# A change to a kernel

A Trainium2 kernel in raw Bass. Each change is traced through the code before it is run; then its result is given, and at the end why.

## The inputs

From the reference program:

~~~python
kernel_name = 'mk_seq_preln_d1_jaxref_r8_125019'
_drawn_inputs = setup_inputs
def setup_inputs(seed: int=0):
    np.random.seed(seed)
    _w = jnp.asarray
    def _L0_attn_setup():
        import jax, jax.numpy as jnp
        import numpy as np
        B, S, HID = (1, 256, 512)
        NH, NKV = (32, 8)
        HD = HID // NH
        GROUPS = NH // NKV
        ROPE_THETA = 10000.0
        def _rope_cos_sin(seq_len, head_dim, dtype=jnp.float32):
            inv_freq = 1.0 / ROPE_THETA ** (jnp.arange(0, head_dim, 2, dtype=jnp.float32) / head_dim)
            t = jnp.arange(seq_len, dtype=jnp.float32)
            freqs = jnp.outer(t, inv_freq)
            emb = jnp.concatenate([freqs, freqs], axis=-1)
            return (jnp.cos(emb).astype(dtype), jnp.sin(emb).astype(dtype))
        def _rotate_half(x):
            x1, x2 = jnp.split(x, 2, axis=-1)
            return jnp.concatenate([-x2, x1], axis=-1)
        def _apply_rope(x, cos, sin):
            return x * cos[None, None] + _rotate_half(x) * sin[None, None]
        key = jax.random.key(seed)
        k1, k2, k3, k4, k5 = jax.random.split(key, 5)
        return {'hidden_states': jax.random.normal(k1, (B, S, HID), jnp.float32), 'Wq': jax.random.normal(k2, (NH * HD, HID), jnp.float32) * 0.02, 'Wk': jax.random.normal(k3, (NKV * HD, HID), jnp.float32) * 0.02, 'Wv': jax.random.normal(k4, (NKV * HD, HID), jnp.float32) * 0.02, 'Wo': jax.random.normal(k5, (HID, NH * HD), jnp.float32) * 0.02}
    _L0_attn_in = _L0_attn_setup()
    def _L0_ffn_setup():
        import jax, jax.numpy as jnp
        import numpy as np
        HIDDEN = 512
        INTER = 1376
        key = jax.random.key(seed)
        k0, k1, k2, k3 = jax.random.split(key, 4)
        scale_h = 1.0 / np.sqrt(HIDDEN)
        scale_i = 1.0 / np.sqrt(INTER)
        return {'x': jax.random.normal(k0, (4, 32, HIDDEN), dtype=jnp.float32), 'w_gate': jax.random.normal(k1, (INTER, HIDDEN), dtype=jnp.float32) * scale_h, 'w_up': jax.random.normal(k2, (INTER, HIDDEN), dtype=jnp.float32) * scale_h, 'w_down': jax.random.normal(k3, (HIDDEN, INTER), dtype=jnp.float32) * scale_i}
    _L0_ffn_in = _L0_ffn_setup()
    _d = {'L0_attn_hidden_states': _L0_attn_in['hidden_states'], 'L0_attn_Wq': _L0_attn_in['Wq'], 'L0_attn_Wk': _L0_attn_in['Wk'], 'L0_attn_Wv': _L0_attn_in['Wv'], 'L0_attn_Wo': _L0_attn_in['Wo'], 'L0_ffn_w_gate': _L0_ffn_in['w_gate'], 'L0_ffn_w_up': _L0_ffn_in['w_up'], 'L0_ffn_w_down': _L0_ffn_in['w_down']}
    _x0 = _d['L0_attn_hidden_states']
    _d['L0_attn_hidden_states'] = jax.random.normal(jax.random.fold_in(jax.random.key(seed), 1), (2, 1024, 512), dtype=_x0.dtype)
    del _x0
    return _d
def setup_inputs(seed=0):
    import zlib
    import numpy as np
    out = dict(_drawn_inputs(seed))
    spreads = {}
    factors = {'L0_attn_Wq': 8.0, 'L0_attn_Wk': 8.0, 'L0_attn_Wv': 2.691, 'L0_attn_Wo': 2.788}
    for name, (base, spread) in spreads.items():
        noise = np.random.default_rng([zlib.crc32(name.encode()), seed]).standard_normal(out[name].shape)
        drawn = base * np.exp(spread * noise) if base else spread * noise
        out[name] = jnp.asarray(drawn.astype(out[name].dtype))
    for name, factor in factors.items():
        out[name] = (out[name] * factor).astype(out[name].dtype)
    return out
~~~

## The kernel

This version passes the check below. Parts that the changes do not touch are left out, as marked.

~~~python
from contextlib import ExitStack
import concourse.bass as bass
from concourse import mybir
ALU = mybir.AluOpType
ACT = mybir.ActivationFunctionType
F32 = mybir.dt.float32
F32R = mybir.dt.float32r
BF16 = mybir.dt.bfloat16
P = 128
HID = 512
KT = HID // P
BATCH, SEQ = 2, 1024
TOK = BATCH * SEQ
# ... lines 14 to 16 left out
HD = HID // NH
GH = NH // NKV
QROWS, KROWS = NH * HD, NKV * HD
QK = QROWS + KROWS
QKV = QK + KROWS
# ... lines 22 to 24 left out
STACK = 6 * HD
STACKM = STACK + PARTS
INTER = 1376
IT = -(-INTER // P)
# ... lines 29 to 31 left out
def wait(engine, sem, value):
    if not (isinstance(value, int) and value <= 0):
        engine.wait_ge(sem, value)
# ... lines 35 to 42 left out
    engine.affine_select(out=tensor[:, :], in_=tensor[:, :], compare_op=ALU.not_equal, fill=1.0, base=0,
                         pattern=[[-1, P]], channel_multiplier=1).then_inc(sem, 1)
# ... lines 45 to 56 left out
def phase_a(nc, x, wqkv_t, cos_t, sin_t, q_parts, k_parts, v_all):
    with ExitStack() as ctx:
        def sb(name, shape, dt):
            return ctx.enter_context(nc.sbuf_tensor(name, shape, dt))
        def ps(name, shape):
            return ctx.enter_context(nc.psum_tensor(name, shape, F32))
        def sem(name):
            return ctx.enter_context(nc.semaphore(name))
        w_raw = sb("a_w_raw", [P, KT, QKV], F32)
        w_hi = sb("a_w_hi", [P, KT, QKV], F32R)
        w_lo = sb("a_w_lo", [P, KT, QKV], F32R)
# ... lines 68 to 76 left out
        xn = sb("a_xn", [P, 2, HID], F32)
        xn_hi = sb("a_xn_hi", [P, 2, HID], F32R)
        xn_lo = sb("a_xn_lo", [P, 2, HID], F32R)
# ... lines 80 to 93 left out
        w_hi_ready = sem("a_w_hi_ready")
        w_lo_ready = sem("a_w_lo_ready")
# ... lines 96 to 101 left out
        xn_hi_done = sem("a_xn_hi_done")
        passed = sem("a_passed")
        xn_lo_done = sem("a_xn_lo_done")
# ... lines 105 to 114 left out
        block = ctx.enter_context(nc.Block())
        def tok(t):
            return bass.ds(t * P, P)
        def store(engine, b):
            for done in (part0_done, part1_done, part2_done):
                engine.wait_ge(done, ST * (b + 1))
            for m in range(PARTS):
                at = bass.ds(b * SEQ, SEQ)
                engine.dma_start(q_parts[m, b * QROWS:(b + 1) * QROWS, :].rearrange("(c p) t -> p c t", p=P),
                                 parts[:, m, 0:QROWS // P, at]).then_inc(parts_out, 16)
                engine.dma_start(k_parts[m, b * KROWS:(b + 1) * KROWS, :],
                                 parts[:, m, QROWS // P, at]).then_inc(parts_out, 16)
        @block.sync
        def _(sp):
            sp.dma_start(x_in[:, 0, :], x[0:P, :]).then_inc(x_loaded[0], 16)
            sp.dma_start(x_in[:, 1, :], x[P:2 * P, :]).then_inc(x_loaded[1], 16)
            sp.dma_start(w_raw[:, :, :], wqkv_t.rearrange("(k p) n -> p k n", p=P)).then_inc(weights_in, 16)
            for b in range(BATCH):
                sp.dma_start(cos[:, b * ST:(b + 1) * ST, :], cos_t.rearrange("(t p) d -> p t d", p=P)).then_inc(tables_in, 16)
                sp.dma_start(sin[:, b * ST:(b + 1) * ST, :], sin_t.rearrange("(t p) d -> p t d", p=P)).then_inc(tables_in, 16)
            def load(t, s):
                sp.wait_ge(xn_done, t - 1)
                sp.dma_start(x_in[:, s, :], x[tok(t), :]).then_inc(x_loaded[s], 16)
            with sp.Fori(1, TT // 2) as pair:
                load(2 * pair, 0)
                load(2 * pair + 1, 1)
            store(sp, 1)
            sp.wait_ge(parts_out, 16 * 2 * PARTS * BATCH)
        @block.gpsimd
        def _(pool):
            identity(pool, pool_const, ident, 0)
            pool.memset(eps[:, :], EPS).then_inc(pool_const, 1)
            pool.memset(v_all[:, :, :, :], 1.0).then_inc(ones_set, 1)
            def add(t, s):
                pool.wait_ge(cos_done, t + 1)
                pool.wait_ge(sin_done, 2 * t + 2)
                wait(pool, rt_done, t - 1)
                pool.tensor_tensor(roped[:, s, :], by_cos[:, s, :], by_sin[:, s, :], ALU.add).then_inc(roped_done, 1)
            def last_part(t, s):
                pool.wait_ge(part1_done, t + 1)
                pool.tensor_tensor(parts[:, 2, :, tok(t)], rest[:, s, :].rearrange("p (c t) -> p c t", c=QKT),
                                   parts[:, 1, :, tok(t)], ALU.subtract).then_inc(part2_done, 1)
            def step(t, s):
                if exists(t - 2):
                    last_part(t - 2, s)
                if exists(t):
                    add(t, s)
            over_tiles(pool, step)
        @block.scalar
        def _(act):
# ... lines 165 to 168 left out
            def hi(t, s):
                act.wait_ge(xt_done, t + 1)
                wait(act, qkv_done, t - 1)
                act.activation(xn_hi[:, s, :], xt_ps[:, s, :], ACT.Copy).then_inc(xn_hi_done, 1)
            def values(t, s):
                act.wait_ge(sin_done, 2 * t + 2)
                src = qkv_ps[:, s, QK:QKV].rearrange("p (g d) -> p g d", d=HD)
# ... lines 176 to 208 left out
        def _(dve):
# ... lines 210 to 226 left out
            def lo(t, s):
# ... lines 228 to 230 left out
            def rotate(t, s):
# ... lines 232 to 240 left out
                for a, b in ((0, half), (half, 0)):
                    dve.tensor_tensor(to[:, :, a:a + half], heads[:, :, b:b + half],
                                      sin[:, bass.ds(t, 1), a:a + half].to_broadcast([P, n, half]),
                                      ALU.mult).then_inc(sin_done, 1)
            def remainder(t, s):
# ... lines 246 to 248 left out
                dve.tensor_tensor(rest[:, s, :].rearrange("p (c t) -> p c t", c=QKT),
                                  rt_ps[:, 0:QK].rearrange("p (c t) -> p c t", c=QKT),
                                  parts[:, 0, :, tok(t)], ALU.subtract).then_inc(rest_done, 1)
            def step(t, s):
# ... lines 253 to 257 left out
                if isinstance(t, int) and t == -2:
                    for k in range(KT):
                        dve.wait_ge(w_hi_ready, k + 1)
                        dve.tensor_tensor(w_lo[:, k, :], w_raw[:, k, :], w_hi[:, k, :].bitcast(F32),
                                          ALU.subtract).then_inc(w_lo_ready, 1)
# ... lines 263 to 269 left out
        def _(pe):
            def x_transposes(t, s):
                pe.wait_ge(xn_done, t + 1)
                wait(pe, xn_lo_done, t - 1)
                for k in range(KT):
                    mm = pe.transpose(xt_ps[:, s, k * P:(k + 1) * P], xn[:, s, k * P:(k + 1) * P], ident[:, :])
                mm.then_inc(xt_done, 1)
            def products(t, s):
                pe.wait_ge(xn_hi_done, t + 1)
                pe.wait_ge(xn_lo_done, t + 1)
# ... lines 280 to 282 left out
                for c0, c1 in ((0, QROWS), (QROWS, QKV)):
                    n = 0
                    for k in range(KT):
                        for a, w in ((xn_hi, w_hi), (xn_hi, w_lo), (xn_lo, w_hi)):
                            mm = pe.matmul(qkv_ps[:, s, c0:c1], a[:, s, k * P:(k + 1) * P], w[:, k, c0:c1],
                                           start=(n == 0), stop=(n == 3 * KT - 1))
                            n += 1
                mm.then_inc(qkv_done, 1)
            def r_transposes(t, s):
                pe.wait_ge(roped_done, t + 1)
                wait(pe, rest_done, t)
                for c in range(QKT):
                    mm = pe.transpose(rt_ps[:, c * P:(c + 1) * P], roped[:, s, c * P:(c + 1) * P], ident[:, :])
                mm.then_inc(rt_done, 1)
            def step(t, s):
# ... lines 298 to 301 left out
                if exists(t):
                    if isinstance(t, int) and t == 0:
                        pe.wait_ge(w_lo_ready, KT)
# ... lines 305 to 307 left out
def phase_b(nc, q_parts, k_parts, v_all, o_rows):
# ... lines 309 to 317 left out
    ERING = 3
# ... lines 319 to 366 left out
    with ExitStack() as ctx:
        def sb(name, shape, dt):
            return ctx.enter_context(nc.sbuf_tensor(name, shape, dt))
        def ps(name, shape, dt=F32):
            return ctx.enter_context(nc.psum_tensor(name, shape, dt))
        def sem(name):
            return ctx.enter_context(nc.semaphore(name))
# ... lines 374 to 397 left out
        turned = sem("b_turned")
# ... lines 399 to 407 left out
        block = ctx.enter_context(nc.Block())
# ... lines 409 to 411 left out
        def _(sp):
            def load(g):
                done = stack_in[g.slot]
                rows = 0
                for m in range(PARTS):
                    copies = PARTS - m
                    for r in range(copies):
                        sp.dma_start(q_stack[g.slot][rows + r * HD:rows + (r + 1) * HD, :, :],
                                     q_parts[m, bass.ds(g.n * GH * HD, GH * HD), :].rearrange("(h d) t -> d h t", d=HD)
                                     ).then_inc(done, 16)
                        sp.dma_start(k_stack[g.slot][rows + r * HD:rows + (r + 1) * HD, :],
                                     k_parts[r, bass.ds(g.n * HD, HD), :]).then_inc(done, 16)
                    rows += copies * HD
                sp.dma_start(v_here[g.slot][:, :, :], v_all[:, bass.ds(g.n, 1), :, :].rearrange("p a j d -> p (a j) d")
                             ).then_inc(done, 16)
            def neg_rows(g):
                sp.wait_ge(turn_copied, g.n + 1)
                for m in range(PARTS):
                    sp.dma_start(q_stack[g.slot][STACK + m:STACK + m + 1, :, :].rearrange("m h (i t) -> m (h i) t", t=P),
                                 neg_max_t[m * UNITS:(m + 1) * UNITS, :]).then_inc(neg_in, 16)
            def store(g, hf):
                sp.wait_ge(o_copied, 2 * g.n + hf + 1)
                sp.dma_start(o_rows[bass.ds(g.n, 1), :, hf * HALF:(hf + 1) * HALF].rearrange("a p t -> (a p) t"),
                             o_sb[:, hf, :]).then_inc(o_stored[hf], 16)
            def step(g):
                if g.has(2):
                    wait(sp, pv_done, NC * g.n)
                    load(g.next(2))
                if not (isinstance(g.n, int) and g.n == 0):
                    store(g.next(-1), 1)
                store(g, 0)
                if g.has(1):
                    neg_rows(g.next(1))
            load(At(0, 0))
            load(At(0, 1))
            neg_rows(At(0, 0))
            over_groups(sp, step)
            store(At(0, NG - 1), 1)
            sp.wait_ge(o_stored[0], 16 * NG)
            sp.wait_ge(o_stored[1], 16 * NG)
        @block.gpsimd
        def _(pool):
# ... lines 454 to 465 left out
            def split(g):
                mx, rs, ng = maxima[:, g.slot, :], max_rest, neg_max
                base = SPLIT * g.n
                pool.wait_ge(max_read, UNITS * (g.n + 1))
                wait_apart(pool, turned, g.n, pool_passed)
                pool.tensor_scalar(ng[:, 0, :], mx, -1.0, None, ALU.mult).then_inc(neg_done, 1)
                wait_apart(pool, neg_done, base + 1, pool_passed)
                pool.tensor_tensor(rs[:, 0, :], mx, ng[:, 0, :], ALU.add).then_inc(neg_done, 1)
                wait_apart(pool, neg_done, base + 2, pool_passed)
                pool.tensor_scalar(ng[:, 1, :], rs[:, 0, :], -1.0, None, ALU.mult).then_inc(neg_done, 1)
                wait_apart(pool, neg_done, base + 3, pool_passed)
                pool.tensor_tensor(rs[:, 1, :], rs[:, 0, :], ng[:, 1, :], ALU.add).then_inc(neg_done, 1)
                wait_apart(pool, neg_done, base + 4, pool_passed)
                pool.tensor_scalar(ng[:, 2, :], rs[:, 1, :], -1.0, None, ALU.mult).then_inc(neg_done, 1)
# ... lines 480 to 484 left out
        @block.scalar
        def _(act):
            def copy_turn(g):
                act.wait_ge(turned, g.n + 1)
                wait(act, neg_in, 16 * PARTS * g.n)
                act.activation(neg_max_t[:, :], turn_ps, ACT.Copy).then_inc(turn_copied, 1)
            def copy_o(g, hf):
                act.wait_ge(pv_done, NC * g.n + (NC if hf else ST // 2))
                wait(act, o_stored[hf], 16 * g.n)
                act.activation(o_sb[:, hf, :], o_ps[:, :], ACT.Copy).then_inc(o_copied, 1)
            def step(g):
                for c in range(NC):
# ... lines 497 to 506 left out
                    if c == 1 and not (isinstance(g.n, int) and g.n == 0):
# ... lines 508 to 513 left out
        @block.vector
        def _(dve):
            dve.wait_ge(mask_set, 2)
            def unit(g, u):
                i, h = unit_of(u)
                w = P * (i + 1)
                b0 = HALF * banks_of(u)[0]
                dve.wait_ge(scores_max, UNITS * g.n + u + 1)
                wait_apart(dve, max_read, UNITS * g.n + u - 3, dve_passed)
                dve.tensor_tensor_reduce(masked[:, u % 4, 0:w], max_ps[:, b0:b0 + w], mask[:, SEQ - w:], 1.0, NEG,
                                         ALU.add, ALU.max, maxima[:, g.slot, h * ST + i:h * ST + i + 1]).then_inc(max_read, 1)
            for u in range(UNITS):
                unit(At(0, 0), u)
            for u in range(AHEAD):
                unit(At(0, 1), u)
            def step(g):
                for here in PLAN:
                    for kind, by, u in here:
                        if kind == "u" and g.has(by):
                            unit(g.next(by), u)
            over_groups(dve, step)
        @block.tensor
        def _(pe):
            def stacked(g):
                pe.wait_ge(stack_in[g.slot], 16 * LOADS * (g.turn + 1))
            def max_scores(g, u):
# ... lines 540 to 547 left out
                for k0 in range(0, w, HALF):
                    n = min(HALF, w - k0)
                    mm = pe.matmul(max_ps[:, b0 + k0:b0 + k0 + n], q_stack[g.slot][0:STACK, h, i * P:(i + 1) * P],
                                   k_stack[g.slot][0:STACK, k0:k0 + n], start=True, stop=True)
                mm.then_inc(scores_max, 1)
            def turn(g, after):
                pe.wait_ge(neg_done, SPLIT * (g.n + 1))
                if after is not None:
                    pe.wait_ge(max_read, UNITS * after.n + TURN - 1)
                pe.transpose(turn_ps, neg_max[:, :, :].rearrange("p m u -> p (m u)"), ident[:, :]).then_inc(turned, 1)
            def exp_scores(g, c, h):
# ... lines 559 to 564 left out
                mm = pe.matmul(exp_ps[:, i % ERING, 0:w], k_stack[g.slot][0:STACKM, j * P:(j + 1) * P],
                               q_stack[g.slot][0:STACKM, h, q0:q0 + w], start=True, stop=c not in DIAG)
                if c in DIAG:
                    mm = pe.matmul(exp_ps[:, i % ERING, 0:P], ident[:, :], future[:, :], start=False, stop=True)
                mm.then_inc(scores_exp, 1)
            def times_values(g, c):
# ... lines 571 to 576 left out
                for h in range(GH):
                    mm = pe.matmul(o_ps[h * 2 * HD:(h + 1) * 2 * HD, o0:o0 + w], v_here[g.slot][:, j, :],
                                   probs[:, c % PRING, h, 0:w], start=(j == 0), stop=(j == (hf + 1) * ST // 2 - 1),
                                   skip_group_check=True)
                mm.then_inc(pv_done, 1)
            def step(g):
                for c in range(NC):
# ... lines 584 to 592 left out
                    elif not (isinstance(g.n, int) and g.n == 0):
# ... lines 594 to 598 left out
                max_scores(At(0, 0), u)
            for u in range(TURN):
                max_scores(At(0, 1), u)
            turn(At(0, 0), At(0, 1))
            for u in range(TURN, AHEAD):
                max_scores(At(0, 1), u)
# ... lines 605 to 617 stand in the diff
            return ctx.enter_context(nc.sbuf_tensor(name, shape, dt))
        def ps(name, shape):
            return ctx.enter_context(nc.psum_tensor(name, shape, F32))
        def sem(name):
            return ctx.enter_context(nc.semaphore(name))
        w_raw = sb("c_w_raw", [P, KT, HID], F32)
# ... lines 624 to 629 stand in the diff
        rsum = sb("c_rsum", [P, 2, NH], F32)
        attn = sb("c_attn", [P, 2, HID], F32)
        attn_hi = sb("c_attn_hi", [P, 2, HID], F32R)
        attn_lo = sb("c_attn_lo", [P, 2, HID], F32R)
        x1_sb = sb("c_x1_sb", [P, 2, HID], F32)
        stats = sb("c_stats", [P, 2, 6], F32)
# ... lines 636 to 638 left out
        xn = sb("c_xn", [P, 2, HID], F32)
        xt_sb = sb("c_xt_sb", [P, 2, HID], F32)
        ot_ps = ps("c_ot_ps", [P, 2, 1024])
        at_ps = ps("c_at_ps", [P, HID])
        y_ps = ps("c_y_ps", [P, HID])
        xt_ps = ps("c_xt_ps", [P, HID])
# ... lines 645 to 650 left out
        w_hi_ready = sem("c_w_hi_ready")
        w_lo_ready = sem("c_w_lo_ready")
# ... lines 653 to 659 left out
        x1_done = sem("c_x1_done")
        stats_done = sem("c_stats_done")
        var_done = sem("c_var_done")
        std_done = sem("c_std_done")
        rstd_done = sem("c_rstd_done")
        xn_done = sem("c_xn_done")
# ... lines 666 to 672 stand in the diff
        def twice(s, t):
            return 16 * (t // 2 + 1) if isinstance(t, int) else 8 * (t - s) + 16
        @block.sync
        def _(sp):
            def load_o(t, s):
                wait(sp, ot_done, t - 1)
                if isinstance(t, int):
                    b, i = t // ST, t % ST
                    sp.dma_start(o_in[:, s, :, :], o_rows[b * NKV:(b + 1) * NKV, :, i * P:(i + 1) * P].rearrange("g p t -> p g t")
                                 ).then_inc(o_loaded[s], 16)
                else:
                    sp.dma_start(o_in[:, s, :, :], o_rows[bass.ds(t // ST * NKV, NKV), :, bass.ds(t % ST * P, P)].rearrange("g p t -> p g t")
                                 ).then_inc(o_loaded[s], 16)
            def load_x(t, s):
                wait(sp, x1_done, t - XRING + 1)
                sp.dma_start(x_in[:, bass.ds(t % XRING, 1), :].rearrange("p a n -> p (a n)"), x[tok(t), :]).then_inc(x_loaded[s], 16)
            def step(t, s):
                if exists(t + 2):
                    load_o(t + 2, s)
                    load_x(t + 2, s)
                if isinstance(t, int) and t == -1:
                    sp.dma_start(w_raw[:, :, :], wo_t.rearrange("(k p) n -> p k n", p=P)).then_inc(w_in, 16)
            over_tiles(sp, step)
            for s in range(2):
                sp.wait_ge(x1_stored[s], 8 * TT)
                sp.wait_ge(xt_stored[s], 8 * TT)
        @block.gpsimd
# ... lines 700 to 705 stand in the diff
            def hi(t, s):
                act.wait_ge(at_done, t + 1)
                wait(act, y_done, t - 1)
                act.activation(attn_hi[:, s, :], at_ps[:, :], ACT.Copy).then_inc(attn_hi_done, 1)
            def std_of(t, s):
                act.wait_ge(var_done, t + 1)
                wait(act, rstd_done, t - 1)
                act.activation(std[:, s, :], mean_var[:, s, 1:2], ACT.Sqrt, bias=eps[:, :]).then_inc(std_done, 1)
            def out(t, s):
                act.wait_ge(xt_done, t + 1)
                if isinstance(t, int):
# ... lines 717 to 719 left out
                act.activation(xt_sb[:, s, :], xt_ps[:, :], ACT.Copy).then_inc(xt_copied, 1)
            def store_x1(t, s):
                act.wait_ge(x1_done, t + 1)
                act.dma_start(x1[tok(t), :], x1_sb[:, s, :]).then_inc(x1_stored[s], 16)
            def store_xt(t, s):
                act.wait_ge(xt_copied, t + 1)
                act.dma_start(xn_t[:, tok(t)].rearrange("(k p) t -> p k t", p=P),
                              xt_sb[:, s, :].rearrange("p (k t) -> p k t", k=KT)).then_inc(xt_stored[s], 16)
            def step(t, s):
                if exists(t + 1):
                    hi(t + 1, 1 - s)
# ... lines 731 to 737 stand in the diff
                    std_of(t, s)
                    store_x1(t, s)
                if exists(t - 1):
                    store_xt(t - 1, 1 - s)
            over_tiles(act, step)
        @block.vector
        def _(dve):
            def divide(t, s):
# ... lines 746 to 748 left out
                rows = ot_ps[:, s, :].rearrange("p (h r) -> p h r", r=2 * HD)
                dve.reciprocal(rsum[:, s, :].unsqueeze(2), rows[:, :, HD:HD + 1]).then_inc(rsum_done, 1)
                dve.wait_ge(rsum_done, t + 1)
                dve.tensor_tensor(attn[:, s, :].rearrange("p (h d) -> p h d", d=HD), rows[:, :, 0:HD],
                                  rsum[:, s, :].unsqueeze(2).to_broadcast([P, NH, HD]), ALU.mult).then_inc(attn_done, 1)
            def lo(t, s):
                dve.wait_ge(attn_hi_done, t + 1)
                dve.tensor_tensor(attn_lo[:, s, :], at_ps[:, :], attn_hi[:, s, :].bitcast(F32),
                                  ALU.subtract).then_inc(attn_lo_done, 1)
            def residual(t, s):
                dve.wait_ge(y_done, t + 1)
                dve.wait_ge(x_loaded[s], twice(s, t))
                if isinstance(t, int):
# ... lines 762 to 765 left out
                dve.tensor_tensor(x1_sb[:, s, :], y_ps[:, :], x_in[:, bass.ds(t % XRING, 1), :].rearrange("p a n -> p (a n)"), ALU.add).then_inc(x1_done, 1)
# ... lines 767 to 771 left out
            def normalise(t, s):
# ... lines 773 to 776 left out
                dve.tensor_scalar(xn[:, s, :], x1_sb[:, s, :], mean_var[:, s, 0:1], rstd[:, s, :],
                                  ALU.subtract, ALU.mult).then_inc(xn_done, 1)
            def step(t, s):
                if exists(t + 2):
                    divide(t + 2, s)
                if exists(t + 1):
# ... lines 783 to 789 stand in the diff
            over_tiles(dve, step)
        @block.tensor
        def _(pe):
            def o_transposes(t, s):
                pe.wait_ge(o_loaded[s], twice(s, t))
                wait(pe, attn_done, t - 1)
                for g in range(NKV):
                    mm = pe.transpose(ot_ps[:, s, g * P:(g + 1) * P], o_in[:, s, g, :], ident[:, :])
                mm.then_inc(ot_done, 1)
            def a_transposes(t, s):
                pe.wait_ge(attn_done, t + 1)
                wait(pe, attn_lo_done, t)
                for k in range(KT):
                    mm = pe.transpose(at_ps[:, k * P:(k + 1) * P], attn[:, s, k * P:(k + 1) * P], ident[:, :])
                mm.then_inc(at_done, 1)
            def products(t, s):
# ... lines 806 to 808 left out
                for k in range(KT):
                    for a, w in ((attn_hi, w_hi), (attn_hi, w_lo), (attn_lo, w_hi)):
                        mm = pe.matmul(y_ps[:, :], a[:, s, k * P:(k + 1) * P], w[:, k, :],
                                       start=(n == 0), stop=(n == 3 * KT - 1))
                        n += 1
                mm.then_inc(y_done, 1)
            def x_transposes(t, s):
                pe.wait_ge(xn_done, t + 1)
                wait(pe, xt_copied, t)
                for k in range(KT):
                    mm = pe.transpose(xt_ps[:, k * P:(k + 1) * P], xn[:, s, k * P:(k + 1) * P], ident[:, :])
                mm.then_inc(xt_done, 1)
            def step(t, s):
# ... lines 822 to 824 left out
                    a_transposes(t + 1, 1 - s)
                if exists(t):
                    if isinstance(t, int) and t == 0:
                        pe.wait_ge(w_lo_ready, KT)
                    products(t, s)
                if exists(t - 1):
# ... lines 831 to 840 stand in the diff
        def sb(name, shape, dt):
            return ctx.enter_context(nc.sbuf_tensor(name, shape, dt))
        def ps(name, shape):
# ... lines 844 to 868 stand in the diff
        xn_lo_done = sem("d_xn_lo_done")
        g_done = sem("d_g_done")
        u_done = sem("d_u_done")
        gate_done = sem("d_gate_done")
        prod_done = sem("d_prod_done")
        h_hi_done = sem("d_h_hi_done")
# ... lines 875 to 1012 stand in the diff
                r = rows(i)
# ... lines 1014 to 1051 stand in the diff
    x1 = nc.dram_tensor("x1", [TOK, HID], F32, kind="Internal").ap()
    xn_t = nc.dram_tensor("xn_t", [HID, TOK], F32, kind="Internal").ap()
# ... lines 1054 to 1061 stand in the diff
    import concourse.bacc as bacc
    from concourse.bass_utils import run_bass_kernel_spmd
    inv_freq = (1.0 / np.float32(10000.0) ** (np.arange(0, HD, 2, dtype=np.float32) / np.float32(HD))).astype(np.float32)
    angle = np.outer(np.arange(SEQ, dtype=np.float32), inv_freq).astype(np.float32)
    cos_t = np.concatenate([np.cos(angle), np.cos(angle)], axis=1).astype(np.float32)
    sin_t = np.concatenate([-np.sin(angle), np.sin(angle)], axis=1).astype(np.float32)
    def turned(w):
        return np.ascontiguousarray(np.asarray(w).T)
    arrays = {
# ... lines 1071 to 1078 stand in the diff
    }
    nc = bacc.Bacc("TRN2", target_bir_lowering=False, num_devices=1)
    args = [nc.dram_tensor(f"in_{name}", a.shape, mybir.dt.from_np(a.dtype), kind="ExternalInput").ap()
            for name, a in arrays.items()]
    out = nc.dram_tensor("out_0", (TOK, HID), F32, kind="ExternalOutput").ap()
    transformer_layer(nc, *args, out)
    r = run_bass_kernel_spmd(nc, [{f"in_{name}": a for name, a in arrays.items()}], core_ids=[0])
    return r.results[0]["out_0"].reshape(BATCH, SEQ, HID)
~~~

## The check

Each version is built for the chip and then run in the instruction-level simulator with its race detector on. The run must end, and the outputs must be finite and agree with the reference within bounds. A version can fail by a data race, a semaphore race, a deadlock, NaN or inf, wrong values, a read of memory that it has not written, or a refusal by the build. The simulator fills memory that was never written with NaN and refuses most reads of bytes that still belong to an earlier tile.

## Change 1, to the kernel above

~~~diff
--- before.py
+++ after.py
@@ -605,13 +605,19 @@
             over_groups(pe, step)
             times_values(At(0, NG - 1), NC - 2)
             times_values(At(0, NG - 1), NC - 1)
-def split_weights(act, dve, k, raw, hi, lo, hi_ready, lo_ready):
-    if act is not None:
-        act.activation(hi, raw, ACT.Copy).then_inc(hi_ready, 1)
-    if dve is not None:
-        dve.wait_ge(hi_ready, k + 1)
-        dve.tensor_tensor(lo, raw, hi.bitcast(F32), ALU.subtract).then_inc(lo_ready, 1)
-def phase_c(nc, x, wo_t, o_rows, x1, xn_t):
+def split_weights(pool, pieces, loaded, hi_ready, lo_ready):
+    def load(k):
+        wait(pool, lo_ready, k - 1)
+        pool.dma_start(pieces[k][1], pieces[k][0]).then_inc(loaded[k % 2], 16)
+    load(0)
+    for k, (_, raw, hi, lo) in enumerate(pieces):
+        if k + 1 < len(pieces):
+            load(k + 1)
+        pool.wait_ge(loaded[k % 2], 16 * (k // 2 + 1))
+        pool.tensor_copy(hi, raw).then_inc(hi_ready, 1)
+        pool.wait_ge(hi_ready, k + 1)
+        pool.tensor_tensor(lo, raw, hi.bitcast(F32), ALU.subtract).then_inc(lo_ready, 1)
+def phase_c(nc, x, wo_t, o_rows, x1, xn_t, wgu_t, w_up):
     XRING = 4
     with ExitStack() as ctx:
         def sb(name, shape, dt):
@@ -624,6 +630,7 @@
         w_hi = sb("c_w_hi", [P, KT, HID], F32R)
         w_lo = sb("c_w_lo", [P, KT, HID], F32R)
         ident = sb("c_ident", [P, P], F32)
+        up_raw = sb("c_up_raw", [P, 2, INTER], F32)
         eps = sb("c_eps", [P, 1], F32)
         o_in = sb("c_o_in", [P, 2, NKV, P], F32)
         x_in = sb("c_x_in", [P, XRING, HID], F32)
@@ -666,7 +673,9 @@
         xt_done = sem("c_xt_done")
         xt_copied = sem("c_xt_copied")
         passed = sem("c_passed")
-        sp_passed = sem("c_sp_passed")
+        up_loaded = [sem(f"c_up_loaded{s}") for s in range(2)]
+        up_hi_ready = sem("c_up_hi_ready")
+        up_lo_ready = sem("c_up_lo_ready")
         block = ctx.enter_context(nc.Block())
         def tok(t):
             return bass.ds(t * P, P)
@@ -700,6 +709,9 @@
         def _(pool):
             identity(pool, pool_const, ident, 0)
             pool.memset(eps[:, :], EPS).then_inc(pool_const, 1)
+            up_hi, up_lo = w_up
+            split_weights(pool, [(wgu_t[k * P:(k + 1) * P, :], up_raw[:, k % 2, :], up_hi[:, k, :], up_lo[:, k, :])
+                                 for k in range(2 * KT)], up_loaded, up_hi_ready, up_lo_ready)
         @block.scalar
         def _(act):
             act.wait_ge(pool_const, 3)
@@ -731,7 +743,7 @@
                 if isinstance(t, int) and t == -1:
                     act.wait_ge(w_in, 16)
                     for k in range(KT):
-                        split_weights(act, None, k, w_raw[:, k, :], w_hi[:, k, :], None, w_hi_ready, None)
+                        act.activation(w_hi[:, k, :], w_raw[:, k, :], ACT.Copy).then_inc(w_hi_ready, 1)
                 if exists(t - 1):
                     out(t - 1, 1 - s)
                 if exists(t):
@@ -783,7 +795,9 @@
                     lo(t + 1, 1 - s)
                 if isinstance(t, int) and t == -1:
                     for k in range(KT):
-                        split_weights(None, dve, k, w_raw[:, k, :], w_hi[:, k, :], w_lo[:, k, :], w_hi_ready, w_lo_ready)
+                        dve.wait_ge(w_hi_ready, k + 1)
+                        dve.tensor_tensor(w_lo[:, k, :], w_raw[:, k, :], w_hi[:, k, :].bitcast(F32),
+                                          ALU.subtract).then_inc(w_lo_ready, 1)
                 if exists(t):
                     residual(t, s)
                     normalise(t, s)
@@ -831,10 +845,11 @@
                     x_transposes(t - 1, 1 - s)
             pe.wait_ge(pool_const, 2)
             over_tiles(pe, step)
-def phase_d(nc, wg_t, wu_t, wd_t, x1, xn_t, out):
+def phase_d(nc, w_up, wd_t, x1, xn_t, out):
     CT = 4
     CW = CT * P
     NCH = TT // CT
+    SPLIT_AT = 4
     def rows(i):
         return min(P, INTER - i * P)
     with ExitStack() as ctx:
@@ -844,25 +859,24 @@
             return ctx.enter_context(nc.psum_tensor(name, shape, F32))
         def sem(name):
             return ctx.enter_context(nc.semaphore(name))
-        w_raw = sb("d_w_raw", [P, 2, INTER], F32)
-        wg = [sb(f"d_wg_{n}", [P, KT, INTER], F32R) for n in ("hi", "lo")]
-        wu = [sb(f"d_wu_{n}", [P, KT, INTER], F32R) for n in ("hi", "lo")]
-        wd = [sb(f"d_wd_{n}", [P, IT, HID], F32R) for n in ("hi", "lo")]
-        xn = sb("d_xn", [P, 1, KT, CW], F32)
-        xn_hi = sb("d_xn_hi", [P, KT, CW], F32R)
-        xn_lo = sb("d_xn_lo", [P, KT, CW], F32R)
-        x1_in = sb("d_x1_in", [P, CT, HID], F32)
+        up_hi, up_lo = w_up
+        wd_raw = sb("d_wd_raw", [P, 2, HID], F32)
+        wd_hi = sb("d_wd_hi", [P, IT, HID], F32R)
+        wd_lo = sb("d_wd_lo", [P, IT, HID], F32R)
+        xn_hi = sb("d_xn_hi", [P, 2, KT, CW], F32R)
+        xn_raw = sb("d_xn_raw", [P, KT, CW], F32)
+        xn_lo = sb("d_xn_lo", [P, 2, KT, CW], F32R)
+        y_sb = sb("d_y_sb", [P, CT, HID], F32)
         gate = sb("d_gate", [P, 2, CW], F32)
-        prod = sb("d_prod", [P, 1, CW], F32)
+        prod = sb("d_prod", [P, CW], F32)
         h_hi = sb("d_h_hi", [P, 2, CW], F32R)
         h_lo = sb("d_h_lo", [P, 2, CW], F32R)
-        out_sb = sb("d_out_sb", [P, 2, HID], F32)
         g_ps = ps("d_g_ps", [P, 2, CW])
         u_ps = ps("d_u_ps", [P, 2, CW])
         y_ps = ps("d_y_ps", [P, CT, HID])
-        w_loaded = [sem(f"d_w_loaded{s}") for s in range(2)]
-        w_hi_ready = sem("d_w_hi_ready")
-        w_lo_ready = sem("d_w_lo_ready")
+        wd_loaded = [sem(f"d_wd_loaded{s}") for s in range(2)]
+        wd_hi_ready = sem("d_wd_hi_ready")
+        wd_lo_ready = sem("d_wd_lo_ready")
         xn_in = sem("d_xn_in")
         x1_loaded = sem("d_x1_loaded")
         xn_hi_done = sem("d_xn_hi_done")
@@ -875,138 +889,119 @@
         h_lo_done = sem("d_h_lo_done")
         y_step = sem("d_y_step")
         out_done = sem("d_out_done")
-        out_stored = [sem(f"d_out_stored{s}") for s in range(2)]
-        steps = []
-        for k in range(KT):
-            for w_dram, w in ((wg_t, wg), (wu_t, wu)):
-                steps.append((w_dram[k * P:(k + 1) * P, :], P, INTER, w[0][:, k, :], w[1][:, k, :]))
-        for i in range(0, IT - 1, 2):
-            steps.append((wd_t[i * P:(i + 2) * P, :].rearrange("(a p) n -> p a n", p=P), P, 2 * HID,
-                          wd[0][:, i:i + 2, :].rearrange("p a n -> p (a n)"), wd[1][:, i:i + 2, :].rearrange("p a n -> p (a n)")))
-        r = rows(IT - 1)
-        steps.append((wd_t[(IT - 1) * P:INTER, :], r, HID, wd[0][0:r, IT - 1, :], wd[1][0:r, IT - 1, :]))
-        W_GU = 2 * KT
+        out_stored = sem("d_out_stored")
         block = ctx.enter_context(nc.Block())
+        def over_chunks(engine, chunk):
+            chunk(0)
+            with engine.Fori(1, NCH - 1) as c:
+                chunk(c)
+            chunk(NCH - 1)
+        def is_first(c):
+            return isinstance(c, int) and c == 0
+        def has_next(c):
+            return not isinstance(c, int) or c + 1 < NCH
+        def slot(tensor, c, k):
+            if isinstance(c, int):
+                return tensor[:, c % 2, k, :]
+            return tensor[:, bass.ds(c % 2, 1), k, :].rearrange("p a t -> p (a t)")
+        def two_back(n, i):
+            return n if i == 0 and IT % 2 else n - 1
         @block.sync
         def _(sp):
-            def load_w(k):
-                src, r, n, _, _ = steps[k]
-                wait(sp, w_lo_ready, k - 1)
-                dst = w_raw[0:r, k % 2, 0:n]
-                if len(src.shape) == 3:
-                    dst = dst.rearrange("p (a n) -> p a n", a=2)
-                sp.dma_start(dst, src).then_inc(w_loaded[k % 2], 16)
             def load_xn(c):
                 wait(sp, xn_lo_done, KT * c)
-                sp.dma_start(xn[:, 0, :, :], xn_t[:, bass.ds(c * CW, CW)].rearrange("(k p) t -> p k t", p=P)).then_inc(xn_in, 16)
+                sp.dma_start(xn_raw[:, :, :], xn_t[:, bass.ds(c * CW, CW)].rearrange("(k p) t -> p k t", p=P)).then_inc(xn_in, 16)
             def load_x1(c):
-                wait(sp, out_done, CT * c)
-                sp.dma_start(x1_in[:, :, :], x1[bass.ds(c * CW, CW), :].rearrange("(a p) n -> p a n", p=P)).then_inc(x1_loaded, 16)
+                wait(sp, out_stored, 16 * CT * c)
+                sp.dma_start(y_sb[:, :, :], x1[bass.ds(c * CW, CW), :].rearrange("(a p) n -> p a n", p=P)).then_inc(x1_loaded, 16)
             def store(c):
                 for a in range(CT):
                     sp.wait_ge(out_done, CT * c + a + 1)
-                    sp.dma_start(out[bass.ds(c * CW + a * P, P), :], out_sb[:, a % 2, :]).then_inc(out_stored[a % 2], 16)
-            load_w(0)
-            load_w(1)
+                    sp.dma_start(out[bass.ds(c * CW + a * P, P), :], y_sb[:, a, :]).then_inc(out_stored, 16)
+            def chunk(c):
+                if has_next(c):
+                    load_xn(c + 1)
+                if not is_first(c):
+                    store(c - 1)
+                load_x1(c)
             load_xn(0)
-            for k in range(2, len(steps)):
-                load_w(k)
-            load_x1(0)
-            load_xn(1)
-            with sp.Fori(0, NCH - 2) as c:
-                store(c)
-                load_x1(c + 1)
-                load_xn(c + 2)
-            store(NCH - 2)
-            load_x1(NCH - 1)
+            over_chunks(sp, chunk)
             store(NCH - 1)
-            sp.wait_ge(out_stored[0], 16 * NCH * CT // 2)
-            sp.wait_ge(out_stored[1], 16 * NCH * CT // 2)
+            sp.wait_ge(out_stored, 16 * CT * NCH)
+        @block.gpsimd
+        def _(pool):
+            split_weights(pool, [(wd_t[i * P:i * P + rows(i), :], wd_raw[0:rows(i), i % 2, :],
+                                  wd_hi[0:rows(i), i, :], wd_lo[0:rows(i), i, :]) for i in range(IT)],
+                          wd_loaded, wd_hi_ready, wd_lo_ready)
         @block.scalar
         def _(act):
-            def weight(k):
-                src, r, n, hi, _ = steps[k]
-                act.wait_ge(w_loaded[k % 2], 16 * (k // 2 + 1))
-                act.activation(hi, w_raw[0:r, k % 2, 0:n], ACT.Copy).then_inc(w_hi_ready, 1)
-            def split_xn(c):
+            def split_xn(c, k):
                 act.wait_ge(xn_in, 16 * (c + 1))
-                wait(act, u_done, IT * c)
-                for k in range(KT):
-                    act.activation(xn_hi[:, k, :], xn[:, 0, k, :], ACT.Copy).then_inc(xn_hi_done, 1)
+                wait(act, u_done, IT * (c - 1))
+                act.activation(slot(xn_hi, c, k), xn_raw[:, k, :], ACT.Copy).then_inc(xn_hi_done, 1)
             def silu(c, i):
                 n = IT * c + i
                 r = rows(i)
                 act.wait_ge(g_done, n + 1)
-                wait(act, prod_done, n - 1)
+                wait(act, prod_done, two_back(n, i))
                 act.activation(gate[0:r, i % 2, :], g_ps[0:r, i % 2, :], ACT.Silu).then_inc(gate_done, 1)
             def hi(c, i):
                 n = IT * c + i
                 r = rows(i)
                 act.wait_ge(prod_done, n + 1)
-                wait(act, y_step, n - 1)
-                act.activation(h_hi[0:r, i % 2, :], prod[0:r, 0, :], ACT.Copy).then_inc(h_hi_done, 1)
-            for k in range(W_GU):
-                weight(k)
-            split_xn(0)
-            for k in range(W_GU, len(steps)):
-                weight(k)
+                wait(act, y_step, two_back(n, i))
+                act.activation(h_hi[0:r, i % 2, :], prod[0:r, :], ACT.Copy).then_inc(h_hi_done, 1)
             def chunk(c):
                 for i in range(IT):
                     silu(c, i)
                     if i >= 1:
                         hi(c, i - 1)
-                hi(c, IT - 1)
-            chunk(0)
-            with act.Fori(1, NCH) as c:
-                split_xn(c)
-                chunk(c)
+                    elif not is_first(c):
+                        hi(c - 1, IT - 1)
+                    if has_next(c) and 0 <= i - SPLIT_AT < KT:
+                        split_xn(c + 1, i - SPLIT_AT)
+            for k in range(KT):
+                split_xn(0, k)
+            over_chunks(act, chunk)
+            hi(NCH - 1, IT - 1)
         @block.vector
         def _(dve):
-            def weight(k):
-                src, r, n, hi, lo = steps[k]
-                split_weights(None, dve, k, w_raw[0:r, k % 2, 0:n], hi, lo, w_hi_ready, w_lo_ready)
-            def split_xn(c):
-                for k in range(KT):
-                    dve.wait_ge(xn_hi_done, KT * c + k + 1)
-                    dve.tensor_tensor(xn_lo[:, k, :], xn[:, 0, k, :], xn_hi[:, k, :].bitcast(F32),
-                                      ALU.subtract).then_inc(xn_lo_done, 1)
+            def split_xn(c, k):
+                dve.wait_ge(xn_hi_done, KT * c + k + 1)
+                wait(dve, u_done, IT * (c - 1))
+                dve.tensor_tensor(slot(xn_lo, c, k), xn_raw[:, k, :], slot(xn_hi, c, k).bitcast(F32),
+                                  ALU.subtract).then_inc(xn_lo_done, 1)
             def product(c, i):
                 n = IT * c + i
                 r = rows(i)
                 dve.wait_ge(gate_done, n + 1)
                 dve.wait_ge(u_done, n + 1)
                 wait(dve, h_lo_done, n)
-                dve.tensor_tensor(prod[0:r, 0, :], u_ps[0:r, i % 2, :], gate[0:r, i % 2, :], ALU.mult).then_inc(prod_done, 1)
+                dve.tensor_tensor(prod[0:r, :], u_ps[0:r, i % 2, :], gate[0:r, i % 2, :], ALU.mult).then_inc(prod_done, 1)
             def lo(c, i):
                 n = IT * c + i
                 r = rows(i)
                 dve.wait_ge(h_hi_done, n + 1)
-                dve.tensor_tensor(h_lo[0:r, i % 2, :], prod[0:r, 0, :], h_hi[0:r, i % 2, :].bitcast(F32),
+                wait(dve, y_step, two_back(n, i))
+                dve.tensor_tensor(h_lo[0:r, i % 2, :], prod[0:r, :], h_hi[0:r, i % 2, :].bitcast(F32),
                                   ALU.subtract).then_inc(h_lo_done, 1)
             def add(c):
                 dve.wait_ge(x1_loaded, 16 * (c + 1))
                 dve.wait_ge(y_step, IT * (c + 1))
                 for a in range(CT):
-                    if isinstance(c, int):
-                        wait(dve, out_stored[a % 2], 16 * (c * CT // 2 + a // 2))
-                    else:
-                        dve.wait_ge(out_stored[a % 2], 16 * (c * (CT // 2) + a // 2))
-                    dve.tensor_tensor(out_sb[:, a % 2, :], y_ps[:, a, :], x1_in[:, a, :], ALU.add).then_inc(out_done, 1)
-            for k in range(W_GU):
-                weight(k)
-            split_xn(0)
-            for k in range(W_GU, len(steps)):
-                weight(k)
+                    dve.tensor_tensor(y_sb[:, a, :], y_ps[:, a, :], y_sb[:, a, :], ALU.add).then_inc(out_done, 1)
             def chunk(c):
                 for i in range(IT):
                     product(c, i)
+                    if i == 0 and not is_first(c):
+                        add(c - 1)
                     lo(c, i)
-            chunk(0)
-            add(0)
-            with dve.Fori(1, NCH) as c:
-                split_xn(c)
-                chunk(c)
-                add(c)
+                    if has_next(c) and 0 <= i - SPLIT_AT < KT:
+                        split_xn(c + 1, i - SPLIT_AT)
+            for k in range(KT):
+                split_xn(0, k)
+            over_chunks(dve, chunk)
+            add(NCH - 1)
         @block.tensor
         def _(pe):
             def up(c, i, w, bank, done):
@@ -1014,38 +1009,37 @@
                 n = 0
                 for k in range(KT):
                     cols = slice(i * P, i * P + r)
-                    for a, b in ((w[0], xn_hi), (w[0], xn_lo), (w[1], xn_hi)):
-                        mm = pe.matmul(bank[0:r, i % 2, :], a[:, k, cols], b[:, k, :], start=(n == 0), stop=(n == 3 * KT - 1))
+                    if i == 0:
+                        pe.wait_ge(xn_lo_done, KT * c + k + 1)
+                    for a, b in ((up_hi, xn_hi), (up_hi, xn_lo), (up_lo, xn_hi)):
+                        mm = pe.matmul(bank[0:r, i % 2, :], a[:, KT * w + k, cols], slot(b, c, k), start=(n == 0), stop=(n == 3 * KT - 1))
                         n += 1
                 mm.then_inc(done, 1)
             def down(c, i):
                 r = rows(i)
                 pe.wait_ge(h_lo_done, IT * c + i + 1)
+                if is_first(c) or i == IT - 1:
+                    pe.wait_ge(wd_lo_ready, i + 1)
                 if i == 0:
                     wait(pe, out_done, CT * c)
                 for a in range(CT):
                     toks = slice(a * P, (a + 1) * P)
-                    for n, (h, w) in enumerate(((h_hi, wd[0]), (h_hi, wd[1]), (h_lo, wd[0]))):
+                    for n, (h, w) in enumerate(((h_hi, wd_hi), (h_hi, wd_lo), (h_lo, wd_hi))):
                         mm = pe.matmul(y_ps[:, a, :], h[0:r, i % 2, toks], w[0:r, i, :],
                                        start=(i == 0 and n == 0), stop=(i == IT - 1 and n == 2))
                 mm.then_inc(y_step, 1)
-            def chunk(c, first=False):
-                pe.wait_ge(xn_lo_done, KT * (c + 1))
+            def chunk(c):
                 for i in range(IT):
-                    n = IT * c + i
-                    wait(pe, prod_done, n - 1)
-                    up(c, i, wg, g_ps, g_done)
-                    up(c, i, wu, u_ps, u_done)
+                    wait(pe, prod_done, two_back(IT * c + i, i))
+                    up(c, i, 0, g_ps, g_done)
+                    up(c, i, 1, u_ps, u_done)
                     if i >= 1:
-                        if first and i == 1:
-                            pe.wait_ge(w_lo_ready, len(steps))
                         down(c, i - 1)
-                down(c, IT - 1)
-            pe.wait_ge(w_lo_ready, W_GU)
-            chunk(0, True)
-            with pe.Fori(1, NCH) as c:
-                chunk(c)
-def transformer_layer(nc, x, wqkv_t, wo_t, wg_t, wu_t, wd_t, cos_t, sin_t, out):
+                    elif not is_first(c):
+                        down(c - 1, IT - 1)
+            over_chunks(pe, chunk)
+            down(NCH - 1, IT - 1)
+def transformer_layer(nc, x, wqkv_t, wo_t, wgu_t, wd_t, cos_t, sin_t, out):
     q_parts = nc.dram_tensor("q_parts", [PARTS, BATCH * QROWS, SEQ], BF16, kind="Internal").ap()
     k_parts = nc.dram_tensor("k_parts", [PARTS, BATCH * KROWS, SEQ], BF16, kind="Internal").ap()
     o_rows = nc.dram_tensor("o_rows", [NG, P, SEQ], F32, kind="Internal").ap()
@@ -1054,8 +1048,9 @@
     with nc.sbuf_tensor("v_all", [P, NG, ST, 2 * HD], F32) as v_all:
         phase_a(nc, x, wqkv_t, cos_t, sin_t, q_parts, k_parts, v_all)
         phase_b(nc, q_parts, k_parts, v_all, o_rows)
-    phase_c(nc, x, wo_t, o_rows, x1, xn_t)
-    phase_d(nc, wg_t, wu_t, wd_t, x1, xn_t, out)
+    with nc.sbuf_tensor("up_hi", [P, 2 * KT, INTER], F32R) as up_hi, nc.sbuf_tensor("up_lo", [P, 2 * KT, INTER], F32R) as up_lo:
+        phase_c(nc, x, wo_t, o_rows, x1, xn_t, wgu_t, (up_hi, up_lo))
+        phase_d(nc, (up_hi, up_lo), wd_t, x1, xn_t, out)
 def kernel(L0_attn_hidden_states, L0_attn_Wq, L0_attn_Wk, L0_attn_Wv, L0_attn_Wo, L0_ffn_w_gate, L0_ffn_w_up,
            L0_ffn_w_down):
     import numpy as np
@@ -1071,8 +1066,7 @@
         "x": np.ascontiguousarray(np.asarray(L0_attn_hidden_states).reshape(TOK, HID)),
         "wqkv_t": turned(np.concatenate([np.asarray(L0_attn_Wq), np.asarray(L0_attn_Wk), np.asarray(L0_attn_Wv)], axis=0)),
         "wo_t": turned(L0_attn_Wo),
-        "wg_t": turned(L0_ffn_w_gate),
-        "wu_t": turned(L0_ffn_w_up),
+        "wgu_t": np.concatenate([turned(L0_ffn_w_gate), turned(L0_ffn_w_up)], axis=0),
         "wd_t": turned(L0_ffn_w_down),
         "cos_t": cos_t,
         "sin_t": sin_t,
~~~

### Trace

1. Hunks in order.
 - `split_weights` becomes a GpSimd routine: DMA, hi, lo, with a two-slot ring and `loaded`, `hi_ready`, `lo_ready`.
 - `phase_c` gains `up_raw` and three semaphore names, drops `sp_passed`, adds a Pool split of eight gate/up pieces, and inlines its own w_hi/w_lo split on ScalarE and VectorE.
 - `phase_d` takes resident `up_hi`/`up_lo`. It gets `wd_raw`, `wd_hi`, `wd_lo`, double `xn_hi`/`xn_lo`, single `xn_raw`, and `y_sb` for both x1 and the output.
 - Chunk loops become `over_chunks`, with the tail of a chunk moved into the next; waits use `two_back`.
 - `transformer_layer` and `kernel` pass one `wgu_t`.

2. Space. INTER = 1376, IT = 11 (ten of 128 rows, then 96), TT = 16, NCH = 4. In phase d, per partition: up pair 2 x 44032 = 88064; wd_raw 4096; wd pair 45056; xn_hi and xn_lo 32768; xn_raw 8192; y_sb 8192; gate 4096; prod 2048; h pair 8192. The sum is 200704. The Trainium skill gives about 208 KiB usable, so about 12,000 remain. Phase c carries 88064 plus roughly 77 KB and is smaller. PSUM in phase d is 2 + 2 + 4 banks, eight exactly.

3. `wgu_t`. The concatenation gives [1024, 1376]; pieces k = 0..3 are gate, 4..7 are up. `a[:, KT * w + k, cols]` with w = 0 feeds `g_ps` and w = 1 feeds `u_ps`. The argument order x, wqkv, wo, wgu, wd, cos, sin matches the new signature.

4. Pool ring. Does load(k) overwrite a slot still being read? load(2) waits `lo_ready` >= 1, and lo of piece 0 is the last reader of slot 0. load(7) waits 6, lo of piece 5. The copy waits `loaded[k % 2]` at 16*(k//2+1): piece 0 at 16, piece 7 at 64 on slot 1. The next DMA on the same semaphore is issued only after the earlier was waited out, so no two in flight share one. `pool.wait_ge(hi_ready, k + 1)` orders lo behind hi. Source and raw are both F32, so the DMA is no cast. The operands are all SBUF, legal for GpSimd; hi is written as F32R, then bitcast to F32 for the subtraction.

5. Who makes phase d's PE wait for `up_lo`? No instruction waits on `up_lo_ready` beyond Pool's own ring, and piece 7's final lo has no waiter. The only thing between is the end of phase c's `nc.Block()` and the start of phase d's. The same boundary also stands between the writes and reads of `v_all`: Pool's ones and ScalarE's values are written in phase a, and phase b's `load` reads them with no wait of its own on a phase-a semaphore. Reuse of SBUF between phases rests on it. The printed lines do not show what the exit emits, so some risk stays here, yet an ordinary engine join covers Pool. Pool's DMAs are all waited by Pool.

6. Removed names. `sp_passed`: the SP block of phase c is printed whole and does not use it. `wg`, `wu`, `x1_in`, `out_sb`, `steps` have no remaining printed use.

7. xn pipeline. load_xn(1) in chunk 0 waits `xn_lo_done` 4; each lo waited its hi, so both readers of `xn_raw` have finished. load_xn(2) waits 8, load_xn(3) 12. Overwriting `xn_hi` slot 0 with chunk 2 happens during c = 1 and waits `u_done` 11, all of chunk 0's products; chunk 3 waits 22. The same wait stands on `xn_lo`. PE at i = 0 waits `KT * c + k + 1` for each k, so chunk 1 starts at 5 and reaches 8 before later i.

8. `two_back` at the odd seam. At chunk 1, i = 0 (n = 11), bank 0 was last used by i = 10 of chunk 0, item 10; the wait is `prod_done` >= 11, right. At i = 1 (n = 12), bank 1 was last used by item 10 - 1 = 9, needing 10; the wait is 11, stricter. At i = 2 (n = 13), the previous user is item 11, needing 12; the wait is 12. The same numbers protect `gate`, and with `y_step` they protect `h_hi` and `h_lo`: hi(1,0) waits 11, after down(0,10).

9. Could the seam deadlock? PE: up(0,10), down(0,9), then up(1,0) after `prod_done` 11. VectorE: product(0,10) needs `h_lo_done` 10, from lo(0,9), whose hi runs on ScalarE straight after silu(0,10). VectorE then sits in lo(0,10) until `h_hi_done` 11. ScalarE performs silu(1,0) first: it needs `g_done` 12 from up(1,0), which needs only `prod_done` 11 and `xn_lo_done` 8, both reached. Then hi(0,10), lo(0,10), and down(0,10) on `h_lo_done` 11. product(1,0) follows, then add(0) on `y_step` 11.

10. Next, PE does up(1,1) on `prod_done` 11 and down(1,0) waits `h_lo_done` 12 and `out_done` 4. add(0) precedes lo(1,0) on VectorE. ScalarE's silu(1,1) needs up(1,1), which precedes down(1,0). This advances. c = 2 and c = 3 repeat it 11 higher.

11. ScalarE in the middle: at c = 2, i = 4, split_xn(3,0) waits `xn_in` 64. SP reaches load_xn(3) after store(0) (`out_done` 4) and load_x1(1) (`out_stored` 64), both satisfied during chunk 1. In c = 1, load_xn(2) is issued ahead of any store and waits 8, earned in chunk 0. No circular wait.

12. `y_sb`. load_x1(c) waits `out_stored` 64*c, the total of all issued stores, so every read of the buffer is over. add(c) waits `x1_loaded` 16*(c+1). With load_x1(2) gated on 128, only one x1 load is in flight. The in-place add is same-element. Store waits `out_done` for each a. `y_ps` restarts at down(c,0) behind `out_done` 4c.

13. Down weights. Chunk 0 waits `wd_lo_ready` i + 1 for each i; later chunks inherit it. The last piece writes 96 rows and `w[0:r, i, :]` reads 96. Pool waits only on itself.

14. prod is one buffer: product(n) waits `h_lo_done` n; lo(n-1) follows hi(n-1), so both readers are done. The same-engine read of prod by lo is ordered through ScalarE's `h_hi_done`.

15. End: after chunk 3, ScalarE's hi(3,10) waits `prod_done` 44 and `y_step` 42; lo(3,10) then raises `h_lo_done` to 44, down(3,10) follows, add(3) waits `y_step` 44 and `x1_loaded` 64. SP ends at `out_stored` 256 = 16 x 16.

16. Legality of dynamic slots: `bass.ds(c % 2, 1)` is in range, and register slices with modulo already appear for VectorE on `x_in`. On PE's moving operand this is new; the operand's partition dim stays whole, so the Trainium skill's dim-0 rule is met. The builder's handling is not printed.

17. Weighing: no failure followed from the lines. The riskiest new access is phase d's read of `up_lo`, closed only by the Block boundary; second is the double `xn_hi`, closed by `wait(act, u_done, IT * (c - 1))`. The expectation is a pass, with a data race as the likeliest alternative.

Verdict before the run: it passes the check (chance of passing: 80 in 100).

### Result

The version passed the check.

## Why change 1 passed

A near version failed with a data race:

~~~text
RaceCondition: Single-core race (core 0)
READ(d_wd_hi) without proper synchronization with prior op WRITE(d_wd_hi) which is Pool instruction #189, but this READ is only synchronized with Pool instructions through #188.
Prior Instruction I-7372 :  PL TensorCopy wait:S[d_wd_loaded0]>=96 out=[dt.float32r@d_wd_hi_set+5120:[[5632, 96], [1, 512]]] in=[dt.float32@d_wd_raw_set:[[1024, 96], [1, 512]]]  update:S[d_wd_hi_ready]++1
[cut]
~~~

From that version to this one:

~~~diff
--- before.py
+++ after.py
@@ -1019,5 +1019,5 @@
                 r = rows(i)
                 pe.wait_ge(h_lo_done, IT * c + i + 1)
-                if is_first(c):
+                if is_first(c) or i == IT - 1:
                     pe.wait_ge(wd_lo_ready, i + 1)
                 if i == 0:
~~~

The easiest break is the last piece of the down weights. `over_chunks` calls `chunk(0)` with an integer, then `chunk(c)` with a loop register. Chunk 0's own trips issue only `down(0, 0)` to `down(0, 9)`. `down(0, 10)` is issued by `down(c - 1, IT - 1)` in the first loop trip, where `c - 1` is not an `int`, so `is_first(c)` is false.

With `if is_first(c):` alone, PE therefore waits for `wd_lo_ready` only up to 10, and piece 10 has no wait. The added `or i == IT - 1` makes that call wait for 11, which follows both the hi copy and the lo subtraction of the piece.

The near version's message fits. Its write is a Pool TensorCopy over 96 partitions into `d_wd_hi` after `d_wd_loaded0` reaches 96. For piece 10, `16 * (k // 2 + 1)` is 96 and `rows(10)` is 96. Synchronization only "through #188" matches a last wait on piece 9. The message does not print the reader; it is likely a matmul of `down(0, 10)`.

The deciding rule is in the code: a test on a Python integer fails for a call deferred into a register loop. The message confirms the missing order. On a chip the near version could multiply by unfinished weights; not run.

The trace in hindsight. The forecast was right, but the place that decides the near version was closed without naming the clause that closes it. Step 13, "Chunk 0 waits `wd_lo_ready` i + 1 for each i", holds for the calls `down(0, i)` of this version, but it does not say where the eleventh wait comes from, and "later chunks inherit it" is loose, since every `down` of piece 10 waits for 11 again. Under `is_first(c)` alone the waits cover i = 0 to 9, values 1 to 10; value 11 comes only from `i == IT - 1`, in the loop trip that issues `down(c - 1, IT - 1)`. Step 9 placed `down(0,10)` after `up(1,0)` correctly, yet step 13 did not use that.

The other numbers recount: 200704 bytes, the `two_back` values, 64, 256. Step 5 rested on what the Block exit emits, and step 16 on unprinted builder handling; the pass settles both for the checker only.

To carry over. When a change defers the last call of a chunk into the next trip of a register loop, check each Python test such as `is_first(c)` against the value that the deferred call really passes, and count the waits it still issues up to the last piece.
